# A change to a kernel

A Trainium2 kernel in Tile for eight cores. Each change is traced through the code before it is run; then its result is given, and at the end why.

## The inputs

From the reference program:

~~~python
kernel_name = 'mk_adj_preln_d1_adj_512_03c6d8'
_drawn_inputs = setup_float32
def setup_float32(seed: int = 0):
    np.random.seed(seed)
    _w = jnp.asarray
    def _rec_inputs():
        import jax
        import jax.numpy as jnp
        _gk = jax.random.key(0)
        x = 7.34e-05 + 1 * jax.random.normal(jax.random.fold_in(_gk, 1), (16, 1024, 512), jnp.float32)
        _w = (1.0 + jnp.arange(1024, dtype=jnp.float32)) ** -0.5
        _w = _w / _w.mean()
        _pij = jnp.clip(0.015625 * _w[:, None] * _w[None, :], 0.0, 1.0)
        _a = jax.random.uniform(jax.random.fold_in(_gk, 2), (1024, 1024)) < _pij
        _a = jnp.logical_or(_a, jnp.swapaxes(_a, -1, -2))
        _a = jnp.logical_or(_a, jnp.eye(1024, dtype=bool))
        _af = _a.astype(jnp.float32)
        adj = _af
        return x, adj
    x, adj = _rec_inputs()
    def _L0_gnn_setup():
        import jax, jax.numpy as jnp
        import numpy as np
        B, N, D, H = (16, 1025, 512, 8)
        LN_EPS = 1e-05
        def _make_mask(key, n):
            n_proto = n - 1
            adj = jax.random.bernoulli(key, 0.03, (n_proto, n_proto)).astype(jnp.float32)
            adj = jnp.clip(adj + adj.T + jnp.eye(n_proto, dtype=jnp.float32), 0.0, 1.0)
            mask = jnp.zeros((n, n), dtype=jnp.float32)
            mask = mask.at[0, :].set(1.0).at[:, 0].set(1.0)
            mask = mask.at[1:, 1:].set(adj)
            return mask
        key = jax.random.key(0)
        ks = jax.random.split(key, 7)
        s = 1.0 / np.sqrt(D)
        return {'x': jax.random.normal(ks[0], (B, N, D), dtype=jnp.float32), 'w_qkv': jax.random.uniform(ks[1], (D, 3 * D), dtype=jnp.float32, minval=-s, maxval=s), 'w_proj': jax.random.uniform(ks[2], (D, D), dtype=jnp.float32, minval=-s, maxval=s), 'b_proj': jnp.zeros((D,), dtype=jnp.float32), 'ln_gamma': jnp.ones((D,), dtype=jnp.float32), 'ln_beta': jnp.zeros((D,), dtype=jnp.float32), 'attn_mask': _make_mask(ks[3], N)}
    _L0_gnn_all = _L0_gnn_setup()
    _L0_gnn_in = {k: v for k, v in _L0_gnn_all.items() if k in ('w_qkv', 'w_proj', 'b_proj', 'ln_gamma', 'ln_beta', )}
    del _L0_gnn_all
    return {
        "x": x,
        "adj": adj,
        "L0_gnn_w_qkv": _L0_gnn_in["w_qkv"],
        "L0_gnn_w_proj": _L0_gnn_in["w_proj"],
        "L0_gnn_b_proj": _L0_gnn_in["b_proj"],
        "L0_gnn_ln_gamma": _L0_gnn_in["ln_gamma"],
        "L0_gnn_ln_beta": _L0_gnn_in["ln_beta"],
    }
def setup_float32(seed=0):
    import zlib
    import numpy as np
    out = dict(_drawn_inputs(seed))
    spreads = {'L0_gnn_b_proj': (0.0, 0.1), 'L0_gnn_ln_gamma': (1.0, 0.2), 'L0_gnn_ln_beta': (0.0, 0.1)}
    factors = {}
    for name, (base, spread) in spreads.items():
        noise = np.random.default_rng([zlib.crc32(name.encode()), seed]).standard_normal(out[name].shape)
        drawn = base * np.exp(spread * noise) if base else spread * noise
        out[name] = jnp.asarray(drawn.astype(out[name].dtype))
    for name, factor in factors.items():
        out[name] = (out[name] * factor).astype(out[name].dtype)
    return out
def setup_inputs():
    return {k: jnp.asarray(v).astype(jnp.bfloat16) for k, v in setup_float32(0).items()}
~~~

## The kernel

This version passes the check below.

~~~python
from contextlib import ExitStack
import concourse.bass as bass
import concourse.tile as tile
from concourse import mybir
from concourse.kernels.custom_comms.mesh import tile_mesh_allgather_device
from concourse.libnrt import ArmIdentity
from concourse.replica_groups import get_dma_mask_from_physical
BF = mybir.dt.bfloat16
F32 = mybir.dt.float32
I32 = mybir.dt.int32
ALU = mybir.AluOpType
ACTF = mybir.ActivationFunctionType
ET = mybir.EngineType
P = 128
N = 1024
D = 512
H = 8
NB = 2
EPS = 1e-5
PREFIX = "L0_gnn_"
CHUNKS = [(0, 0, 512), (0, 512, 512), (1, 0, 256), (1, 256, 256), (1, 512, 128), (1, 640, 128), (1, 768, 128), (1, 896, 128)]
LAT = 150
QLEAD = -8
VLEAD = -1
GS = 1
PK0 = 2
PKL = 2
PST = 2
PST2 = 2
POOL_MT = (0, 1, 2, 3)
ORDER = (0, 4, 1, 5, 2, 6, 3, 7)
BUFS = dict(T=3, r=2, P=24, E=6, z=3, o=4, z2=3, osb=4, ot=3)
def input_shard_spec():
    return {"x": (("core_a", "core_b", "hbm"), None, None)}
class Buf:
    def __init__(self, tag, make):
        self.tag, self.make, self.users, self.t = tag, make, [], None
class Task:
    def __init__(self, key, opts, emit, deps=(), allocs=(), uses=(), score=False):
        self.key, self.opts, self.emit, self.score = key, opts, emit, score
        self.allocs = list(allocs)
        self.deps = [d for d in deps if d is not None]
        for b in uses:
            b.users.append(self)
        self.end = self.start = self.eng = None
def plan(tasks, bufs, pre):
    ring, free = {}, {"PE": 0, "ACT": 0, "DVE": 0, "POOL": 0, "SP": 0}
    waiting, order = list(tasks), []
    pe_score = [False]
    for b in pre:
        ring.setdefault(b.tag, []).append(b)
    t = 0
    def slot(tag, ahead=0):
        r = ring.setdefault(tag, [])
        i = len(r) + ahead - bufs.get(tag, 1)
        if i < 0:
            return 0
        if i >= len(r) or any(u.end is None for u in r[i].users):
            return None
        return max([u.end for u in r[i].users] + [0])
    def ready_at(k):
        m = 0
        for d in k.deps:
            if d.end is None:
                return None
            m = max(m, d.end + (0 if k.score and d.score else LAT))
        for b in k.allocs:
            a = slot(b.tag)
            if a is None:
                return None
            m = max(m, a + LAT)
        return m
    while waiting:
        progress = True
        while progress:
            progress = False
            cands = []
            for k in waiting:
                if all(free[e] > t for e, _ in k.opts):
                    continue
                a = ready_at(k)
                if a is not None and a <= t:
                    cands.append(k)
            cands.sort(key=lambda k: k.key)
            taken = set()
            for k in cands:
                es = [(e, d) for e, d in k.opts if free[e] <= t and e not in taken]
                if not es:
                    continue
                e, d = es[0]
                if e == "PE":
                    if k.score and not pe_score[0]:
                        nxt = None
                        for i in range(1, (GS if k.key < 96 else 1) + 1):
                            nxt = slot("T", i)
                            if nxt is None or nxt + LAT > t + 270 * i:
                                nxt = None
                                break
                        others = any(c is not k and not c.score and c.opts[0][0] == "PE" for c in cands)
                        if nxt is None and others:
                            continue
                    if not k.score and pe_score[0] and any(c.score for c in cands):
                        continue
                    if k.score != pe_score[0]:
                        d += 130
                        pe_score[0] = k.score
                if ready_at(k) is None or ready_at(k) > t:
                    continue
                taken.add(e)
                k.start, k.end, k.eng = t, t + d, e
                free[e] = t + d
                for b in k.allocs:
                    ring.setdefault(b.tag, []).append(b)
                order.append(k)
                waiting.remove(k)
                progress = True
        nxt = [f for f in free.values() if f > t]
        for k in waiting:
            a = ready_at(k)
            if a is not None and a > t:
                nxt.append(a)
        if not nxt:
            if waiting:
                raise RuntimeError("plan stuck")
            break
        t = min(nxt)
    return order
def careful(tc, ins, out):
    nc = tc.nc
    x, adj = ins["x"], ins["adj"]
    w_qkv, w_proj = ins[PREFIX + "w_qkv"], ins[PREFIX + "w_proj"]
    vin = [ins[PREFIX + n] for n in ("b_proj", "ln_gamma", "ln_beta")]
    with ExitStack() as es:
        const = es.enter_context(tc.sbuf_pool(name="f_const", bufs=1))
        work = es.enter_context(tc.sbuf_pool(name="f_work", bufs=2))
        dram = es.enter_context(tc.tile_pool(name="f_dram", bufs=1, space=bass.MemoryType.DRAM))
        ps_s = es.enter_context(tc.psum_pool(name="f_ps_s", bufs=2))
        ps_r = es.enter_context(tc.psum_pool(name="f_ps_r", bufs=1))
        mine = dram.tile([NB * N, D], BF, name="f_mine", addr_space="Local")
        every = dram.tile([8, NB * N, D], BF, name="f_every", addr_space="Local")
        ident = const.tile([P, P], BF, name="f_ident")
        nc.gpsimd.memset(ident[:], 1.0)
        nc.gpsimd.affine_select(out=ident[:], in_=ident[:], compare_op=ALU.is_equal, fill=0.0, base=0,
                                pattern=[[-1, P]], channel_multiplier=1)
        mhalf = const.tile([P, 1], F32, name="f_mhalf")
        nc.gpsimd.memset(mhalf[:], -0.5)
        wqkv = const.tile([P, 4, 3 * D], BF, name="f_wqkv")
        nc.sync.dma_start(out=wqkv[:], in_=w_qkv[:, :].rearrange("(k p) e -> p k e", p=P))
        wp = const.tile([P, 4, D], BF, name="f_wp")
        nc.sync.dma_start(out=wp[:], in_=w_proj[:, :].rearrange("(k p) e -> p k e", p=P))
        bb, gb, be = (const.tile([P, D], BF, name=f"f_vec{i}") for i in range(3))
        for t, v in zip((bb, gb, be), vin):
            nc.sync.dma_start(out=t[:], in_=v[None, :].to_broadcast([P, D]))
        def normalise(dst, src):
            st = work.tile([P, 6], F32, name="f_st", tag="f_st")
            mv = work.tile([P, 2], F32, name="f_mv", tag="f_mv")
            rs = work.tile([P, 1], F32, name="f_rs", tag="f_rs")
            nc.vector.bn_stats(out=st[:], in_=src)
            nc.vector.bn_aggr(out=mv[:], in_=st[:])
            nc.gpsimd.tensor_scalar(out=rs[:], in0=mv[:, 1:2], scalar1=EPS, scalar2=None, op0=ALU.add)
            nc.gpsimd.tensor_tensor(out=rs[:], in0=rs[:], in1=mhalf[:], op=ALU.pow)
            nc.vector.tensor_scalar(out=dst, in0=src, scalar1=mv[:, 0:1], scalar2=rs[:], op0=ALU.subtract, op1=ALU.mult)
        def flip(dst, src, n):
            for k in range(0, n, 4):
                pt = ps_r.tile([P, 4, P], BF, name="f_pt", tag="f_pt")
                for j in range(4):
                    nc.tensor.transpose(pt[:, j, :], src[:, (k + j) * P:(k + j + 1) * P], ident[:])
                nc.scalar.copy(out=dst[:, k:k + 4, :], in_=pt[:])
        for b in range(NB):
            hT = const.tile([P, 4, N], BF, name="f_hT", tag="f_hT")
            qT = const.tile([64, H, N], BF, name="f_qT", tag="f_qT")
            kT = const.tile([64, H, N], BF, name="f_kT", tag="f_kT")
            vt = const.tile([P, 8, D], BF, name="f_vt", tag="f_vt")
            for t in range(8):
                xt = work.tile([P, D], BF, name="f_x", tag="f_x")
                nc.sync.dma_start(out=xt[:], in_=x[b, t * P:(t + 1) * P, :])
                z = work.tile([P, D], BF, name="f_z", tag="f_z")
                normalise(z[:], xt[:])
                nc.vector.tensor_scalar(out=z[:], in0=z[:], scalar1=0.0, scalar2=None, op0=ALU.max)
                flip(hT[:, :, t * P:(t + 1) * P], z, 4)
            for h in range(H):
                for i, dst in ((0, qT), (1, kT)):
                    for half in range(2):
                        ps = ps_r.tile([P, 512], F32, name="f_psq", tag="f_ps")
                        c = i * D + h * 64
                        for k in range(4):
                            nc.tensor.matmul(ps[0:64, :], lhsT=wqkv[:, k, c:c + 64], rhs=hT[:, k, half * 512:half * 512 + 512],
                                             start=(k == 0), stop=(k == 3))
                        nc.vector.tensor_copy(out=dst[:, h, half * 512:half * 512 + 512], in_=ps[0:64, :])
            for t in range(8):
                ps = ps_r.tile([P, 512], F32, name="f_psv", tag="f_ps")
                for k in range(4):
                    nc.tensor.matmul(ps[:], lhsT=hT[:, k, t * P:(t + 1) * P], rhs=wqkv[:, k, 2 * D:3 * D],
                                     start=(k == 0), stop=(k == 3))
                nc.vector.tensor_copy(out=vt[:, t, :], in_=ps[:])
            for t in range(8):
                ar = work.tile([P, N], BF, name="f_adj", tag="f_adj")
                nc.sync.dma_start(out=ar[:], in_=adj[t * P:(t + 1) * P, :])
                drop = work.tile([P, N], F32, name="f_drop", tag="f_drop")
                nc.vector.tensor_scalar(out=drop[:], in0=ar[:], scalar1=0.0, scalar2=-3e38, op0=ALU.is_equal, op1=ALU.mult)
                osb = work.tile([P, D], BF, name="f_osb", tag="f_osb")
                for h in range(H):
                    S = ps_s.tile([P, N], F32, name="f_S", tag="f_S")
                    for half in range(2):
                        nc.tensor.matmul(S[:, half * 512:half * 512 + 512], lhsT=qT[:, h, t * P:(t + 1) * P],
                                         rhs=kT[:, h, half * 512:half * 512 + 512], start=True, stop=True)
                    sm = work.tile([P, N], F32, name="f_sm", tag="f_sm")
                    nc.vector.tensor_tensor(out=sm[:], in0=S[:], in1=drop[:], op=ALU.add)
                    mx = work.tile([P, 1], F32, name="f_mx", tag="f_mx")
                    nc.vector.tensor_reduce(out=mx[:], in_=sm[:], axis=mybir.AxisListType.X, op=ALU.max)
                    nc.vector.tensor_scalar(out=mx[:], in0=mx[:], scalar1=-0.125, scalar2=None, op0=ALU.mult)
                    pr = work.tile([P, N], BF, name="f_pr", tag="f_pr")
                    tot = work.tile([P, 1], F32, name="f_tot", tag="f_tot")
                    nc.scalar.activation(out=pr[:], in_=sm[:], func=ACTF.Exp, scale=0.125, bias=mx[:], accum_out=tot[:])
                    nc.vector.reciprocal(out=tot[:], in_=tot[:])
                    prT = work.tile([P, 8, P], BF, name="f_prT", tag="f_prT")
                    flip(prT, pr, 8)
                    po = ps_r.tile([P, 512], F32, name="f_po", tag="f_ps")
                    for m in range(8):
                        nc.tensor.matmul(po[:, 0:64], lhsT=prT[:, m, :], rhs=vt[:, m, h * 64:(h + 1) * 64],
                                         start=(m == 0), stop=(m == 7))
                    nc.vector.tensor_scalar(out=osb[:, h * 64:(h + 1) * 64], in0=po[:, 0:64], scalar1=tot[:], scalar2=None,
                                            op0=ALU.mult)
                ot = work.tile([P, 4, P], BF, name="f_ot", tag="f_ot")
                flip(ot, osb, 4)
                ps = ps_r.tile([P, 512], F32, name="f_psp", tag="f_ps")
                for k in range(4):
                    nc.tensor.matmul(ps[:], lhsT=ot[:, k, :], rhs=wp[:, k, :], start=(k == 0), stop=(k == 3))
                o = work.tile([P, D], BF, name="f_o", tag="f_o")
                nc.vector.tensor_tensor(out=o[:], in0=ps[:], in1=bb[:], op=ALU.add)
                z = work.tile([P, D], BF, name="f_z2", tag="f_z")
                normalise(z[:], o[:])
                xt = work.tile([P, D], BF, name="f_x2", tag="f_x")
                nc.sync.dma_start(out=xt[:], in_=x[b, t * P:(t + 1) * P, :])
                nc.vector.tensor_tensor(out=z[:], in0=z[:], in1=gb[:], op=ALU.mult)
                nc.vector.tensor_tensor(out=z[:], in0=z[:], in1=be[:], op=ALU.add)
                nc.vector.tensor_tensor(out=z[:], in0=z[:], in1=o[:], op=ALU.add)
                nc.vector.tensor_tensor(out=z[:], in0=z[:], in1=xt[:], op=ALU.add)
                nc.sync.dma_start(out=mine[b * N + t * P:b * N + (t + 1) * P, :], in_=z[:])
        tile_mesh_allgather_device(tc, every[:], mine[:], replica_groups=[list(range(8))])
        for r in range(8):
            for b in range(NB):
                nc.sync.dma_start(out=out[2 * r + b, :, :], in_=every[r, b * N:(b + 1) * N, :])
def kernel(tc, ins, outs):
    nc = tc.nc
    x, adj = ins["x"], ins["adj"]
    w_qkv, w_proj = ins[PREFIX + "w_qkv"], ins[PREFIX + "w_proj"]
    b_proj, gamma, beta = ins[PREFIX + "b_proj"], ins[PREFIX + "ln_gamma"], ins[PREFIX + "ln_beta"]
    out = outs[0]
    place = {}
    for k in range(512):
        a = ArmIdentity(k, n=512)
        place[(k // 128, a.logical)] = a.pa
    def route(k, arm, rank):
        base = arm.logical - arm.logical % 8
        src, dst = place[(k // 128, base + rank)], place[(k // 128, base)]
        return dst, get_dma_mask_from_physical(src.phys, dst.phys)
    outer = ExitStack()
    keep = outer.enter_context(tc.sbuf_pool(name="keep", bufs=1))
    with ExitStack() as es:
        const = es.enter_context(tc.sbuf_pool(name="const", bufs=1))
        work = es.enter_context(tc.sbuf_pool(name="work", bufs=2))
        small = es.enter_context(tc.sbuf_pool(name="small", bufs=6))
        dram = es.enter_context(tc.tile_pool(name="dram", bufs=1, space=bass.MemoryType.DRAM))
        ps_s = es.enter_context(tc.psum_pool(name="ps_s", bufs=BUFS["T"]))
        ps_r = es.enter_context(tc.psum_pool(name="ps_r", bufs=BUFS["r"]))
        land = [dram.tile([8, nn, D], BF, name=f"land{i}", addr_space="Local") for i, (_, _, nn) in enumerate(CHUNKS)]
        flags = keep.tile([P, 8, 1], F32, name="flags")
        verdict = keep.tile([P, 1], I32, name="verdict")
        cc = es.enter_context(
            tc.collective(replica_groups=[list(range(8))], shared_outs=[z[:] for z in land] + [flags[:]],
                          sems=len(CHUNKS) + 1)
        )
        es.enter_context(tc.manual_schedule(engines={ET.PE, ET.Activation, ET.DVE, ET.Pool, ET.SP}))
        engs = {"PE": nc.tensor, "ACT": nc.scalar, "DVE": nc.vector, "POOL": nc.gpsimd, "SP": nc.sync}
        tasks = []
        def task(*a, **k):
            t = Task(*a, **k)
            tasks.append(t)
            return t
        def wbuf(tag, shape, dt=BF):
            return Buf(tag, lambda: work.tile(shape, dt, name=tag, tag=tag, bufs=BUFS[tag]))
        def rbuf(shape, dt=F32):
            return Buf("r", lambda: ps_r.tile(shape, dt, name="r", tag="r"))
        def cbuf(tag, shape):
            return Buf(tag, lambda: const.tile(shape, BF, name=tag, tag=tag))
        def arrival(ns):
            k = Task(0, [], None)
            k.end = ns
            return k
        ident = const.tile([P, P], BF, name="ident")
        nc.gpsimd.memset(ident[:], 1.0)
        nc.gpsimd.affine_select(
            out=ident[:], in_=ident[:], compare_op=ALU.is_equal, fill=0.0, base=0,
            pattern=[[-1, P]], channel_multiplier=1,
        )
        mhalf = const.tile([P, 4], F32, name="mhalf")
        nc.gpsimd.memset(mhalf[:], -0.5)
        xs, xin = [[], []], [[], []]
        def load_x(b, q, eng, ns):
            t = const.tile([P, 2, D], BF, name=f"x{b}_{q}")
            eng.dma_start(out=t[:], in_=x[b, 256 * q:256 * q + 256, :].rearrange("(t p) d -> p t d", p=P))
            xs[b] += [t[:, 0, :], t[:, 1, :]]
            a = arrival(ns)
            xin[b] += [a, a]
        wq, win = [None] * 3, [None] * 3
        def load_w(i, eng, ns):
            wq[i] = const.tile([P, 4, D], BF, name=f"w{i}")
            eng.dma_start(out=wq[i][:], in_=w_qkv[:, i * D:(i + 1) * D].rearrange("(k p) e -> p k e", p=P))
            win[i] = arrival(ns)
        adjs, adjin, adjbuf = [], [], []
        for q in range(4):
            load_x(0, q, nc.scalar if q % 2 else nc.sync, 2900 + 700 * q)
        load_w(1, nc.sync, 7200)
        load_w(0, nc.scalar, 8600)
        pre = []
        for nt in range(4):
            b = wbuf("P", [P, N])
            b.t = b.make()
            pre.append(b)
            nc.sync.dma_start(out=b.t[:], in_=adj[nt * P:(nt + 1) * P, :])
            adjs.append(b.t[:])
            adjin.append(arrival(9400 + 750 * nt))
            adjbuf.append(b)
        load_w(2, nc.sync, 13500)
        adjb = cbuf("hT1", [P, 4, N])
        adjb.t = adjb.make()
        pre.append(adjb)
        nc.sync.dma_start(out=adjb.t[:], in_=adj[512:1024, :].rearrange("(t p) m -> p t m", p=P))
        for t in range(4):
            adjs.append(adjb.t[:, t, :])
            adjin.append(arrival(16500))
            adjbuf.append(adjb)
        for q in range(4):
            load_x(1, q, nc.sync, 18000 + 800 * q)
        wp = const.tile([P, 4, D], BF, name="wp")
        nc.sync.dma_start(out=wp[:], in_=w_proj[:, :].rearrange("(k p) e -> p k e", p=P))
        wpin = arrival(23000)
        vecs = []
        for nm, v in (("bb", b_proj), ("gb", gamma), ("be", beta)):
            t = const.tile([P, D], BF, name=nm)
            nc.sync.dma_start(out=t[:], in_=v[None, :].to_broadcast([P, D]))
            vecs.append(t)
        bb, gb, be = vecs
        vin = arrival(24000)
        units, stream = [], []
        turns = [(ci, p) for ci in range(len(CHUNKS)) for p in range(4)]
        for ci, p in turns:
            b, n0, nn = CHUNKS[ci]
            g = 512 // nn
            mts = {1: ORDER, 2: (0, 1, 4, 5, 2, 3, 6, 7), 4: tuple(range(8))}[g]
            u = dict(ci=ci, b=b, n0=n0, nn=nn, p=p, P={}, first=len(stream))
            stream += [(u, list(mts[i:i + g])) for i in range(0, 8, g)]
            u["last"] = len(stream) - 1
            units.append(u)
        def need(b, p, half):
            return min(u["first"] for u in units if u["b"] == b and u["p"] == p and (u["n0"] >= 512) == (half == 1))
        hT = [Buf("hT0", lambda: const.tile([P, 4, N], BF, name="hT0", tag="hT0")), cbuf("hT1", [P, 4, N])]
        maskT = const.tile([P, 8, N], I32, name="maskT")
        vt = [const.tile([P, 8, H, 65], BF, name=f"v{b}") for b in range(NB)]
        for b in range(NB):
            nc.gpsimd.memset(vt[b][:, :, :, 64:65], 1.0)
        def rstd(dst, var, n):
            ve = small.tile([P, n], F32, name="ve", tag=f"ve{n}")
            nc.gpsimd.tensor_scalar(out=ve[:], in0=var, scalar1=EPS, scalar2=None, op0=ALU.add)
            nc.gpsimd.tensor_tensor(out=dst, in0=ve[:], in1=mhalf[:, 0:n], op=ALU.pow)
        def copy(e, dst, src):
            if e == "ACT":
                nc.scalar.copy(out=dst, in_=src)
            else:
                nc.vector.tensor_copy(out=dst, in_=src)
        hin = {}
        lnst = {}
        EV = -1000
        def ln(b, t, key):
            q = (b, t // 2)
            def stats(e):
                if t % 2 == 0:
                    lnst[q] = (small.tile([P, 2, 6], F32, name="st", tag="st"),
                               small.tile([P, 2, 2], F32, name="mv", tag="mv"),
                               small.tile([P, 2], F32, name="rs", tag="rs"))
                st, mv, rs = lnst[q]
                nc.vector.bn_stats(out=st[:, t % 2, :], in_=xs[b][t])
                nc.vector.bn_aggr(out=mv[:, t % 2, :], in_=st[:, t % 2, :])
            s = task(key, [("DVE", 820)], stats, deps=[xin[b][t], hin.get(("s", b, t - 1))])
            hin[("s", b, t)] = s
            if t % 2 == 0:
                return
            def rs_(e):
                rstd(lnst[q][2][:], lnst[q][1][:, :, 1], 2)
            r = task(key - 50, [("POOL", 950)], rs_, deps=[s])
            for tt in (t - 1, t):
                zb, pb = wbuf("z", [P, D]), rbuf([P, 4, P], BF)
                def app(e, tt=tt, zb=zb):
                    st, mv, rs = lnst[q]
                    nc.vector.tensor_scalar(
                        out=zb.t[:], in0=xs[b][tt], scalar1=mv[:, tt % 2, 0:1], scalar2=rs[:, tt % 2:tt % 2 + 1],
                        op0=ALU.subtract, op1=ALU.mult)
                def tr(e, zb=zb, pb=pb):
                    for k in range(4):
                        nc.tensor.transpose(pb.t[:, k, :], zb.t[:, k * P:(k + 1) * P], ident[:])
                def ev(e, tt=tt, pb=pb):
                    dst = hT[b].t[:, :, tt * P:(tt + 1) * P]
                    if e == "ACT":
                        nc.scalar.activation(out=dst, in_=pb.t[:], func=ACTF.Relu)
                    else:
                        nc.vector.tensor_scalar(out=dst, in0=pb.t[:], scalar1=0.0, scalar2=None, op0=ALU.max)
                z = task(key - 20, [("DVE", 330)], app, deps=[r], allocs=[zb])
                x_ = task(key, [("PE", 430 if b == 0 else 270)], tr, deps=[z], allocs=[pb], uses=[zb])
                hin[(b, tt)] = task(EV + key, [("ACT", 480), ("DVE", 350)], ev, deps=[x_, hin.get((b, 0))],
                                    allocs=[hT[b]] if tt == 0 else [], uses=[pb])
                def xb(e, tt=tt):
                    engs[e].tensor_tensor(out=xs[b][tt], in0=xs[b][tt], in1=be[:], op=ALU.add)
                hin[("x", b, tt)] = task(need(b, 3, 0) + tt, [("POOL", 1110), ("DVE", 340)], xb, deps=[z, vin])
        d1 = need(1, 0, 0)
        for t in range(8):
            ln(0, t, -200 + t)
        for t in range(8):
            ln(1, t, d1 - 30 + 2 * t)
        mrd = {}
        for mt in range(8):
            for g in range(2):
                pb = rbuf([P, 4, P], BF)
                key = ORDER.index(mt) - 2 if g == 0 else need(0, 0, 1) - 12 + mt
                def tr(e, mt=mt, g=g, pb=pb):
                    for j in range(4):
                        nc.tensor.transpose(pb.t[:, j, :], adjs[4 * g + j][:, mt * P:(mt + 1) * P], ident[:])
                def ev(e, mt=mt, g=g, pb=pb):
                    dst = maskT[:, mt, g * 512:(g + 1) * 512].rearrange("p (a b) -> p a b", a=4)
                    if mt in POOL_MT:
                        nc.vector.tensor_scalar(out=dst, in0=pb.t[:], scalar1=0.0, scalar2=None, op0=ALU.not_equal)
                    else:
                        nc.vector.tensor_scalar(out=dst, in0=pb.t[:], scalar1=0.0, scalar2=-1.0,
                                                op0=ALU.not_equal, op1=ALU.mult)
                a = task(key, [("PE", 270)], tr, deps=[adjin[4 * g + j] for j in range(4)], allocs=[pb],
                         uses=[adjbuf[4 * g + j] for j in range(4)])
                mrd[(mt, g)] = task(EV + key, [("DVE", 600)], ev, deps=[a], uses=[pb])
        qk, qkb = {}, {}
        for b in range(NB):
            for p in range(4):
                for which, half in ((1, 0), (0, 0), (1, 1), (0, 1)):
                    pb, ob = rbuf([P, 512]), cbuf(f"qk{which}{p}{half}", [P, 512])
                    n = need(b, p, 0 if which else half)
                    key = n + QLEAD + (4 if which and half else 0)
                    def mm(e, b=b, p=p, which=which, half=half, pb=pb):
                        for k in range(4):
                            nc.tensor.matmul(pb.t[:], lhsT=wq[which][:, k, p * P:(p + 1) * P],
                                             rhs=hT[b].t[:, k, half * 512:half * 512 + 512], start=(k == 0), stop=(k == 3))
                    def ev(e, pb=pb, ob=ob):
                        copy(e, ob.t[:], pb.t[:])
                    a = task(key, [("PE", 1060)], mm, deps=[win[which]] + [hin[(b, 4 * half + i)] for i in range(4)],
                             allocs=[pb], uses=[hT[b]])
                    qk[(b, p, which, half)] = task(EV + key, [("DVE", 620), ("ACT", 480)], ev, deps=[a], allocs=[ob], uses=[pb])
                    qkb[(b, p, which, half)] = ob
        vrd = {}
        for b in range(NB):
            for p in range(4):
                for g in range(2):
                    pb = rbuf([P, 4, P])
                    key = need(b, p, 0) + VLEAD + 2 * g
                    def mm(e, b=b, p=p, g=g, pb=pb):
                        for i in range(4):
                            for k in range(4):
                                nc.tensor.matmul(pb.t[:, i, :], lhsT=hT[b].t[:, k, (4 * g + i) * P:(4 * g + i + 1) * P],
                                                 rhs=wq[2][:, k, p * P:(p + 1) * P], start=(k == 0), stop=(k == 3))
                    def ev(e, b=b, p=p, g=g, pb=pb):
                        copy(e, vt[b][:, 4 * g:4 * g + 4, 2 * p:2 * p + 2, 0:64],
                             pb.t[:].rearrange("p m (h d) -> p m h d", h=2))
                    a = task(key, [("PE", 1060)], mm, deps=[win[2]] + [hin[(b, 4 * g + i)] for i in range(4)],
                             allocs=[pb], uses=[hT[b]])
                    vrd[(b, p, g)] = task(EV + key, [("DVE", 620), ("ACT", 480)], ev, deps=[a], uses=[pb])
        prev = None
        for s, (u, mts) in enumerate(stream):
            b, n0, nn, p, ci = u["b"], u["n0"], u["nn"], u["p"], u["ci"]
            g, qh = len(mts), n0 // 512
            T = Buf("T", lambda: ps_s.tile([P, 2, 512], F32, name="T", tag="T"))
            E, Pt = wbuf("E", [P, 512, 2]), wbuf("P", [P, 512, 2])
            khs = sorted({mt // 4 for mt in mts})
            def sc(e, b=b, p=p, n0=n0, nn=nn, qh=qh, mts=mts, T=T):
                qb = qkb[(b, p, 0, qh)].t
                for i, mt in enumerate(mts):
                    kb = qkb[(b, p, 1, mt // 4)].t
                    mo = (mt % 4) * P
                    for a in range(2):
                        r = slice(64 * a, 64 * a + 64)
                        nc.tensor.matmul(T.t[:, a, i * nn:(i + 1) * nn], lhsT=kb[r, mo:mo + P],
                                         rhs=qb[r, n0 % 512:n0 % 512 + nn], start=True, stop=True)
            def ex(e, T=T, E=E):
                nc.scalar.activation(out=E.t[:].rearrange("p n a -> p a n"), in_=T.t[:], func=ACTF.Exp, scale=0.125)
            prev = task(s, [("PE", 270)], sc, deps=[prev, qk[(b, p, 0, qh)]] + [qk[(b, p, 1, h)] for h in khs],
                        allocs=[T], uses=[qkb[(b, p, 0, qh)]] + [qkb[(b, p, 1, h)] for h in khs], score=True)
            x_ = task(s, [("ACT", 905)], ex, deps=[prev], allocs=[E], uses=[T])
            runs = []
            for i, mt in enumerate(mts):
                if runs and (mt in POOL_MT) == runs[-1][2]:
                    runs[-1][1] = i + 1
                else:
                    runs.append([i, i + 1, mt in POOL_MT])
            for ri, (i0, i1, pl) in enumerate(runs):
                def mk(e, E=E, Pt=Pt, i0=i0, i1=i1, pl=pl, mts=mts, n0=n0, nn=nn):
                    w = slice(i0 * nn, i1 * nn)
                    o_, i_ = (z.t[:].rearrange("p n a -> p (n a)").bitcast(I32)[:, w] for z in (Pt, E))
                    m = maskT[:, mts[i0]:mts[i0] + i1 - i0, n0:n0 + nn]
                    if i1 - i0 == 1:
                        m = m[:, 0, :]
                    else:
                        o_, i_ = (z.rearrange("p (g n) -> p g n", n=nn) for z in (o_, i_))
                    engs[e].tensor_tensor(out=o_, in0=i_, in1=m, op=ALU.mult if pl else ALU.bitwise_and)
                n = (i1 - i0) * nn
                mtask = task(s, [("POOL", 100 + 2 * n)] if pl else [("DVE", 70 + 1.05 * n)], mk,
                             deps=[x_, u["P"][mts[0]][2] if ri else None] + [mrd[(mt, qh)] for mt in mts[i0:i1]], allocs=[Pt] if ri == 0 else [], uses=[E])
                for i in range(i0, i1):
                    u["P"][mts[i]] = (Pt, i * nn, mtask)
        recips = const.tile([P, NB, 8, H], F32, name="recips")
        ones = const.tile([P, P], BF, name="ones")
        nc.gpsimd.memset(ones[:], 1.0)
        allnorms = []
        for ci, (b, n0, nn) in enumerate(CHUNKS):
            nt = nn // P
            us = [u for u in units if u["ci"] == ci]
            osb = Buf("osb", lambda: work.tile([P, 4, D], BF, name="osb", tag="osb", bufs=BUFS["osb"]))
            ysb = osb
            norms = []
            for u in us:
                for hs in ((0, 1),) if nt < 4 else ((0,), (1,)):
                    pb = rbuf([P, 512])
                    nh, h0 = len(hs), 2 * u["p"] + hs[0]
                    key = u["last"] + 2
                    def av(e, u=u, hs=hs, pb=pb, b=b, nt=nt):
                        for t in range(nt):
                            for j, a in enumerate(hs):
                                c = 65 * (t * len(hs) + j)
                                for i, mt in enumerate(ORDER):
                                    Pt, off, _ = u["P"][mt]
                                    nc.tensor.matmul(pb.t[:, c:c + 65],
                                                     lhsT=Pt.t[:, off + t * P:off + (t + 1) * P, a],
                                                     rhs=vt[b][:, mt, 2 * u["p"] + a, :], start=(i == 0), stop=(i == 7))
                    def nm(e, h0=h0, nh=nh, pb=pb, nt=nt, osb=osb, b=b, n0=n0):
                        o4 = pb.t[:, 0:65 * nt * nh].rearrange("p (t h e) -> p t h e", t=nt, h=nh)
                        r = recips[:, b, n0 // P:n0 // P + nt, h0:h0 + nh]
                        nc.vector.reciprocal(out=r, in_=o4[:, :, :, 64])
                        dst = osb.t[:, 0:nt, h0 * 64:(h0 + nh) * 64].rearrange("p t (h e) -> p t h e", h=nh)
                        nc.vector.tensor_tensor(out=dst, in0=o4[:, :, :, 0:64],
                                                in1=r[:, :, :, None].to_broadcast([P, nt, nh, 64]), op=ALU.mult)
                    x_ = task(key, [("PE", 270 * nt * nh)], av,
                              deps=[u["P"][m][2] for m in range(8)] + [vrd[(b, u["p"], g)] for g in range(2)],
                              allocs=[pb], uses=list({id(u["P"][m][0]): u["P"][m][0] for m in range(8)}.values()))
                    norms.append(task(EV + key, [("DVE", 280 + 70 * nt * nh)], nm, deps=[x_] + norms[:1],
                                      allocs=[osb] if not norms else [], uses=[pb]))
            allnorms += norms
            ys = []
            for t in range(nt):
                pb, ot, pc, ob, z2 = rbuf([P, 4, P], BF), wbuf("ot", [P, 4, P]), rbuf([P, 512]), wbuf("o", [P, D]), wbuf("z2", [P, D])
                key = us[-1]["last"] + (2 + PST * t if nn == 512 else (PK0 if ci < 4 else PKL) + PST2 * t)
                sm = {}
                def pa(e, t=t, pb=pb, osb=osb):
                    for k in range(4):
                        nc.tensor.transpose(pb.t[:, k, :], osb.t[:, t, k * P:(k + 1) * P], ident[:])
                def pae(e, pb=pb, ot=ot):
                    copy(e, ot.t[:], pb.t[:])
                def pp(e, ot=ot, pc=pc):
                    for k in range(4):
                        nc.tensor.matmul(pc.t[:], lhsT=ot.t[:, k, :], rhs=wp[:, k, :], start=(k == 0), stop=(k == 3))
                def po(e, pc=pc, ob=ob):
                    nc.vector.tensor_tensor(out=ob.t[:], in0=pc.t[:], in1=bb[:], op=ALU.add)
                def st(e, ob=ob, sm=sm):
                    sm["st"] = small.tile([P, 6], F32, name="st2", tag="st2")
                    sm["mv"] = small.tile([P, 2], F32, name="mv2", tag="mv2")
                    sm["rs"] = small.tile([P, 1], F32, name="rs2", tag="rs2")
                    nc.vector.bn_stats(out=sm["st"][:], in_=ob.t[:])
                    nc.vector.bn_aggr(out=sm["mv"][:], in_=sm["st"][:])
                def rs(e, sm=sm):
                    rstd(sm["rs"][:], sm["mv"][:, 1:2], 1)
                    sm["nm"] = small.tile([P, 1], F32, name="nm2", tag="nm2")
                    nc.gpsimd.tensor_scalar(out=sm["nm"][:], in0=sm["mv"][:, 0:1], scalar1=sm["rs"][:], scalar2=-1.0,
                                            op0=ALU.mult, op1=ALU.mult)
                def zz(e, ob=ob, z2=z2, sm=sm):
                    if e == "ACT":
                        nc.scalar.activation(out=z2.t[:], in_=ob.t[:], func=ACTF.Identity, scale=sm["rs"][:], bias=sm["nm"][:])
                    else:
                        nc.vector.tensor_scalar(out=z2.t[:], in0=ob.t[:], scalar1=sm["rs"][:], scalar2=sm["nm"][:],
                                                op0=ALU.mult, op1=ALU.add)
                def zg(e, z2=z2):
                    nc.vector.tensor_tensor(out=z2.t[:], in0=z2.t[:], in1=gb[:], op=ALU.mult)
                def ox(e, ob=ob, b=b, i=n0 // P + t):
                    engs[e].tensor_tensor(out=ob.t[:], in0=ob.t[:], in1=xs[b][i], op=ALU.add)
                def yy(e, t=t, ob=ob, z2=z2, ysb=ysb):
                    engs[e].tensor_tensor(out=ysb.t[:, t, :], in0=z2.t[:], in1=ob.t[:], op=ALU.add)
                a1 = task(key, [("PE", 270)], pa, deps=norms, allocs=[pb], uses=[osb])
                a2 = task(EV + key, [("DVE", 350), ("ACT", 480)], pae, deps=[a1], allocs=[ot], uses=[pb])
                a3 = task(key, [("PE", 1060)], pp, deps=[a2, wpin], allocs=[pc], uses=[ot])
                a4 = task(EV + key, [("DVE", 620)], po, deps=[a3, vin], allocs=[ob], uses=[pc])
                a5 = task(key, [("DVE", 820)], st, deps=[a4], uses=[ob])
                a6 = task(key - 500, [("POOL", 1050)], rs, deps=[a5])
                a7 = task(key, [("DVE", 330), ("ACT", 480)], zz, deps=[a6], allocs=[z2], uses=[ob])
                a8 = task(key, [("DVE", 340)], zg, deps=[a7], uses=[z2])
                a9 = task(key, [("DVE", 340), ("POOL", 1110)][:1 if ci > 2 else 2], ox, deps=[a7, hin[("x", b, n0 // P + t)]], uses=[ob])
                ys.append(task(key, [("DVE", 340), ("POOL", 1110)][:1 if ci > 2 else 2], yy, deps=[a8, a9], uses=[ob, z2]))
            def ship(e, ci=ci, b=b, n0=n0, nn=nn, nt=nt, ysb=ysb):
                y = ysb.t
                ld = land[ci]
                slot = cc.sems[ci]
                own = out[b, n0:n0 + nn, :].rearrange("(t p) d -> p t d", p=P)
                others = out.rearrange("(r b) n d -> b r n d", b=2)[b, 1:8, n0:n0 + nn, :].rearrange("r (a n) d -> a r (n d)", a=16)
                src = ld[1:8].rearrange("r (a n) d -> a r (n d)", a=16)
                for k, arm in enumerate(tc.SwitchCoreId([ET.Pool, ET.SP], n=512)):
                    rank = arm.logical % 8
                    if rank:
                        pa, m = route(k, arm, rank)
                        cc.remote_dma(
                            ld[rank].rearrange("(t p) d -> p t d", p=P), y[:, 0:nt, :],
                            remote_sem=slot, pid=pa.pnc, routing_id=pa.rid, dma_engine_mask=m)
                    else:
                        cc.wait_entry_barrier(synchronizes=[ld[:]])
                        inc = sum(route(k, arm, r)[1].bit_count() for r in range(1, 8))
                        cc.wait_inc(slot, inc, acquire=[ld[:]])
                        nc.sync.dma_start(out=own, in_=y[:, 0:nt, :])
                        nc.sync.dma_start(out=others, in_=src)
            sh = task(us[-1]["last"] + 6, [("POOL", 1500)], ship, deps=ys)
            ysb.users.append(sh)
        okt = const.tile([P, 1], BF, name="okt")
        okf = const.tile([P, 1], F32, name="okf")
        fb_ = rbuf([P, 1])
        def ck1(e):
            flat = recips[:].rearrange("p b t h -> p (b t h)")
            lo = const.tile([P, NB * 8 * H], BF, name="lo")
            hi = const.tile([P, NB * 8 * H], BF, name="hi")
            nc.vector.tensor_scalar(out=lo[:], in0=flat, scalar1=1e-20, scalar2=None, op0=ALU.is_ge)
            nc.vector.tensor_scalar(out=hi[:], in0=flat, scalar1=1e20, scalar2=None, op0=ALU.is_le)
            nc.vector.tensor_tensor(out=lo[:], in0=lo[:], in1=hi[:], op=ALU.mult)
            nc.vector.tensor_reduce(out=okt[:], in_=lo[:], axis=mybir.AxisListType.X, op=ALU.min)
        def ck2(e):
            nc.tensor.matmul(fb_.t[:], lhsT=ones[:], rhs=okt[:], start=True, stop=True)
        def ck3(e):
            nc.vector.tensor_scalar(out=okf[:], in0=fb_.t[:], scalar1=float(P), scalar2=None, op0=ALU.is_ge)
        def ck4(e):
            cc.remote_dma_broadcast_einops(flags[:], okf[:], remote_sem=cc.sems[len(CHUNKS)],
                                           repeat="R p f -> S p R f")
            cc.wait_inc(cc.sems[len(CHUNKS)], 16, acquire=[flags[:]])
        def ck5(e):
            nc.vector.tensor_reduce(out=verdict[:], in_=flags[:].rearrange("p r f -> p (r f)"),
                                    axis=mybir.AxisListType.X, op=ALU.min)
        LATE = len(stream)
        c1 = task(LATE + 3, [("DVE", 900)], ck1, deps=allnorms)
        c2 = task(LATE + 3, [("PE", 200)], ck2, deps=[c1], allocs=[fb_])
        c3 = task(EV, [("DVE", 150)], ck3, deps=[c2], uses=[fb_])
        c4 = task(LATE, [("POOL", 1000)], ck4, deps=[c3])
        task(10 * LATE, [("DVE", 150)], ck5, deps=[c4] + ys)
        order = plan(tasks, BUFS, pre)
        for k in order:
            for b in k.allocs:
                b.t = b.make()
            k.emit(k.eng)
    good = nc.values_load(verdict[0:1, 0:1], min_val=0, max_val=1)
    with tc.If(good == 0):
        careful(tc, ins, out)
    outer.close()
~~~

## The check

Each version is built for the chip and then run in the instruction-level simulator with its race detector on. The run must end, and the outputs must be finite and agree with the reference within bounds. A version can fail by a data race, a semaphore race, a deadlock, NaN or inf, wrong values, a read of memory that it has not written, or a refusal by the build. The simulator fills memory that was never written with NaN and refuses most reads of bytes that still belong to an earlier tile. Tile gives a tile its slot at its first write; tiles of one tag take their slots in the order in which the code first writes them, while other ready work may be reordered; a deadlock over slots is found when the kernel is built. The race detector takes semaphore waits and drains, with what follows from them, as order. Queue order serves between TensorE's matmuls and transposes, except in the row-tile case below; on another engine it does not order a compute instruction's write after an earlier compute instruction's read, whatever the distance. It also counts as data races, when nothing orders them, two engines on one PSUM bank and 32-partition quadrant, reads included; two matmuls from different row tiles of one tiling mode into one bank and quadrant; and two Pool instructions in which different Q7 cores both read or both write the same 16 partitions, the cores being counted from each operand's start partition. A wait on an engine's compute instruction covers its earlier compute instructions. Most reads of SBUF or PSUM bytes last written under another tensor's name are refused, padding included.

## Change 1, to the kernel above

~~~diff
--- before.py
+++ after.py
@@ -309,27 +309,31 @@
             eng.dma_start(out=wq[i][:], in_=w_qkv[:, i * D:(i + 1) * D].rearrange("(k p) e -> p k e", p=P))
             win[i] = arrival(ns)
         adjs, adjin, adjbuf = [], [], []
-        for q in range(4):
-            load_x(0, q, nc.scalar if q % 2 else nc.sync, 2900 + 700 * q)
-        load_w(1, nc.sync, 7200)
-        load_w(0, nc.scalar, 8600)
         pre = []
-        for nt in range(4):
+        def load_adj(nt, eng, ns):
             b = wbuf("P", [P, N])
             b.t = b.make()
             pre.append(b)
-            nc.sync.dma_start(out=b.t[:], in_=adj[nt * P:(nt + 1) * P, :])
+            eng.dma_start(out=b.t[:], in_=adj[nt * P:(nt + 1) * P, :])
             adjs.append(b.t[:])
-            adjin.append(arrival(9400 + 750 * nt))
+            adjin.append(arrival(ns))
             adjbuf.append(b)
-        load_w(2, nc.sync, 13500)
+        load_x(0, 0, nc.sync, 2900)
+        load_x(0, 1, nc.scalar, 3600)
+        for nt in range(4):
+            load_adj(nt, nc.scalar if nt % 2 else nc.sync, 4400 + 720 * nt)
+        load_w(1, nc.sync, 8000)
+        load_w(0, nc.scalar, 9500)
+        load_x(0, 2, nc.sync, 10300)
+        load_x(0, 3, nc.scalar, 11000)
+        load_w(2, nc.sync, 12500)
         adjb = cbuf("hT1", [P, 4, N])
         adjb.t = adjb.make()
         pre.append(adjb)
         nc.sync.dma_start(out=adjb.t[:], in_=adj[512:1024, :].rearrange("(t p) m -> p t m", p=P))
         for t in range(4):
             adjs.append(adjb.t[:, t, :])
-            adjin.append(arrival(16500))
+            adjin.append(arrival(15500))
             adjbuf.append(adjb)
         for q in range(4):
             load_x(1, q, nc.sync, 18000 + 800 * q)
@@ -417,7 +421,12 @@
             ln(0, t, -200 + t)
         for t in range(8):
             ln(1, t, d1 - 30 + 2 * t)
-        mrd = {}
+        mrd, binary = {}, []
+        for t in range(8):
+            def nz(e, t=t):
+                engs[e].tensor_scalar(out=adjs[t], in0=adjs[t], scalar1=0.0, scalar2=None, op0=ALU.not_equal)
+            binary.append(task(-190 + t if t < 4 else need(0, 0, 1) - 20 + t, [("DVE", 330), ("POOL", 1100)][::1 if t < 4 else -1], nz,
+                               deps=[adjin[t]], uses=[adjbuf[t]]))
         for mt in range(8):
             for g in range(2):
                 pb = rbuf([P, 4, P], BF)
@@ -427,14 +436,14 @@
                         nc.tensor.transpose(pb.t[:, j, :], adjs[4 * g + j][:, mt * P:(mt + 1) * P], ident[:])
                 def ev(e, mt=mt, g=g, pb=pb):
                     dst = maskT[:, mt, g * 512:(g + 1) * 512].rearrange("p (a b) -> p a b", a=4)
-                    if mt in POOL_MT:
-                        nc.vector.tensor_scalar(out=dst, in0=pb.t[:], scalar1=0.0, scalar2=None, op0=ALU.not_equal)
+                    one = 1.0 if mt in POOL_MT else -1.0
+                    if e == "ACT":
+                        nc.scalar.activation(out=dst, in_=pb.t[:], func=ACTF.Copy, scale=one)
                     else:
-                        nc.vector.tensor_scalar(out=dst, in0=pb.t[:], scalar1=0.0, scalar2=-1.0,
-                                                op0=ALU.not_equal, op1=ALU.mult)
-                a = task(key, [("PE", 270)], tr, deps=[adjin[4 * g + j] for j in range(4)], allocs=[pb],
+                        nc.vector.tensor_scalar(out=dst, in0=pb.t[:], scalar1=one, scalar2=None, op0=ALU.mult)
+                a = task(key, [("PE", 270)], tr, deps=[binary[4 * g + j] for j in range(4)], allocs=[pb],
                          uses=[adjbuf[4 * g + j] for j in range(4)])
-                mrd[(mt, g)] = task(EV + key, [("DVE", 600)], ev, deps=[a], uses=[pb])
+                mrd[(mt, g)] = task(EV + key, [("ACT", 480), ("DVE", 600)], ev, deps=[a], uses=[pb])
         qk, qkb = {}, {}
         for b in range(NB):
             for p in range(4):
~~~

### Trace

1. Hunks in order.
 - Hunk 1, loads: `load_adj` replaces the inline adjacency loop. The queue order becomes x0_0, x0_1, adj 0-3 alternating between SP and ACT, w1, w0, x0_2, x0_3, w2, then adjb. Touched: tag "P" slots 0-3, the `pre` list and arrival estimates.
 - Hunk 2, `binary`: eight new tasks apply `not_equal` 0.0 in place on `adjs[t]`, on DVE or POOL, and join the users of `adjbuf[t]`.
 - Hunk 3, mask eviction: `ev` multiplies by `one` on ACT (Copy with scale) or DVE. The transposes depend on `binary`, and the task's opts gain ACT.

2. Indices after the reordered loads. `xs[b] +=` and `xin[b] +=` rely on q ascending. For b=0 the calls are q=0,1, then 2,3, so `xs[0][4]` is still rows 512-639. `load_adj` runs nt=0..3 and fills `adjs[0..3]` before the adjb loop appends 4..7. `wq[1]`, `wq[0]` and `wq[2]` are stored by index. Nothing shifts.

3. Slots for the P tiles. `b.make()` and the DMA come in order nt=0,1,2,3, on SP, ACT, SP, ACT. First writes of one tag take slots in code order, so different queues do not matter. `pre` holds four P buffers and then adjb, as before, so `ring["P"]` starts at length 4 and `ring["hT1"]` at 1. No tile is added, so no space is needed.

4. The arrival numbers 4400+720*nt, 8000, 9500 and so on are only estimates inside `plan`. Could an early estimate let an engine read before the DMA lands? The instructions are emitted in program order with the DMA first, and Tile generates the semaphores for the true dependency. An estimate affects only what `plan` decides, the planned times, the order and the engine of a task, and not the true dependency.

5. The new `nz`, with t bound by default argument: `engs[e].tensor_scalar(out=adjs[t], in0=adjs[t], ... op0=ALU.not_equal)`. For t=0 the AP is a whole [128,1024] bf16 tile. For t=4..7 it is `adjb.t[:, t, :]`, also [128,1024]. Both are in SBUF, so POOL is allowed. `[::1 if t < 4 else -1]` reverses the option list for t>=4, and `emit(k.eng)` passes "DVE" or "POOL", both keys of `engs`.
 Could in-place operation in a two-port DVE mode corrupt data? The hazard on the Trainium skill's VectorE page is partial overlap. Here input and output addresses are identical, so each port writes back only positions it read itself.
 On POOL, core k reads and writes its own 16 partitions of one operand starting at partition 0, so no two cores touch the same group.

6. Order around `nz`. Writer before: the DMA. Reader after: the transposes `adjs[4 * g + j][:, mt * P:(mt + 1) * P]`. Their deps are `binary[4 * g + j]` for j=0..3, so `plan` places all four nz before the first transpose of that g in emission order. Tile then sees a RAW from DVE/POOL to PE. Reuse after: `uses=[adjbuf[t]]` adds nz to the buffer's users, so `slot("P")` and `slot("hT1")` wait for it too.

7. Mask values. After nz the data is exactly 0.0 or 1.0 in bf16. The transpose preserves it. For mt in (0,1,2,3) `one` is 1.0 and int32 gets 0 or 1, used by `ALU.mult` on POOL. For mt=4..7 it is -1.0 and int32 gets 0 or -1, all bits set, used by `bitwise_and`. The product -1.0*0.0 is -0.0, which converts to 0. These equal the former masks.

8. Legality of the ACT eviction: input bf16 in PSUM, output int32 in SBUF, func Copy, scale an immediate. The Trainium skill's ScalarE page says ACTIVATE computes func(scale*in+bias) and that a multiply by a constant and a copy run there; Copy is in every table set. An int32 output is not listed explicitly. It is a 4-byte SBUF write of exact integers, so rounding is immaterial. The integer conversion is a small residual risk, not a demonstrated fault.

9. PSUM. `rbuf([P, 4, P], BF)` takes 1 KiB, padded to a bank. T takes 3 tiles of 2 banks and r takes 2 banks: 8 in all, unchanged. Does ACT reading pb meet PE writing the same bank? The next r tile in that slot waits for release by `ev`, which is in pb's users. Two live r tiles sit in different banks. One `ev` is done by one engine only, so ACT and DVE do not share pb.
 `maskT` is written by ACT and DVE in disjoint slices and is read through `mrd` deps by the mask tasks.

10. Can `plan` get stuck through r and hT1? The first eviction of `ln(1, 0)` allocates hT1, so it needs all users of adjb ended: nz 4..7 and the eight g=1 transposes. If two ln(1) transposes held both r slots first, the g=1 transposes could never start. Numbers: `need(0,0,1)` = 32 and d1 = 64. nz 4..7 have keys 16..19, g=1 transposes 20..27, ln(1) stats 34 and up, ln(1) transposes 34 and up.
 nz is ready at 15500+150, x1 data only at 18000+150. nz has the lower key on DVE and may also use POOL, so all four start no later than the first ln(1) stats. The chain stats 820 twice, rstd 950, app 330 then leaves the g=1 transposes ready first. With an r slot free both kinds become candidates and the lower key wins. The cycle does not form.

11. The same question at the start: ln(0) transposes have keys from -200, g=0 transposes -2..5, nz 0..3 -190..-187. Evictions for ln(0) need only hT0, which is free, and mask evictions need no allocation. Each r holder therefore drains. The P ring reuses entry 0 at the 21st stream P tile; its users are nz 0 and the g=0 transposes, which need only arrivals and r slots.

12. One more r holder: b=1 qk evictions allocate `qk...` tags still used by b=0 scores, while AV also needs r. Could the shifted timing issue two such matmuls too early? The keys, from 56 upward, place them behind the b=0 AVs that are ready, and the diff alters neither their keys nor their deps. It does move work from DVE to ACT, so the planned times move. Whether `plan` raises "plan stuck" cannot be settled fully by hand; nothing printed forces it.

13. Small tiles: `st`, `mv`, `rs` in `ln` have 6 slots. The four ln(0) pairs finish before ln(1) runs far, and ln(1) adds four, so the later arrival of x0_2 and x0_3 creates no cycle.

14. Weighing. The riskiest new access is the in-place rewrite of `adjs[t]` between the DMA and the transposes; it is closed by `deps=[binary[4 * g + j] for j in range(4)]` and by `uses=[adjbuf[t]]`. Mask values are unchanged and banks stay separate. What remains is the int32 ACT output and a planner stall under shifted times, neither shown by the code. The forecast is a pass.

Verdict before the run: it passes the check (chance of passing: 85 in 100).

### Result

The version was refused by the build.

~~~text
AssertionError: tensor_scalar on nc.gpsimd: op0=not_equal and op1=bypass must each be one of bypass, add, subtract, mult, max, min, is_equal, is_gt, is_ge, is_le, is_lt, the Pool engine's TENSOR_SCALAR op set (neuron-cc: NCC_IXCG966 "Instruction engine check failed (Pool)"; a bit-vector op pair is a Vector-engine-only form there, NCC_IBIR766). not_equal and the bit-vector ops run on nc.vector.tensor_scalar; divide, pow, mod and abs_max on neither engine's tensor_scalar
~~~

## Trying a fix

The message refuses a `tensor_scalar` on `nc.gpsimd` with `op0=not_equal` and `op1=bypass`, because `not_equal` is outside Pool's op set. The only such call is in `nz`, which change 1 added: `engs[e].tensor_scalar(..., scalar2=None, op0=ALU.not_equal)`. Each `nz` task lists DVE and POOL, so `plan` may give one to POOL; `k.emit("POOL")` then reaches `nc.gpsimd`. The older `not_equal` evictions named `nc.vector`. The other Pool `tensor_scalar` calls, in `rstd`, `rs` and `normalise`, use add or mult, which are listed. A repair can supply the same 0/1 test in listed ops. Comparing with zero twice does so: the first `is_equal` gives 1 for zero, and the second inverts it. Dropping the POOL option would discard the change's balancing and alter the plan.

~~~diff
--- before.py
+++ after.py
@@ -425,5 +425,6 @@
         for t in range(8):
             def nz(e, t=t):
-                engs[e].tensor_scalar(out=adjs[t], in0=adjs[t], scalar1=0.0, scalar2=None, op0=ALU.not_equal)
+                engs[e].tensor_scalar(out=adjs[t], in0=adjs[t], scalar1=0.0, scalar2=0.0,
+                                      op0=ALU.is_equal, op1=ALU.is_equal)
             binary.append(task(-190 + t if t < 4 else need(0, 0, 1) - 20 + t, [("DVE", 330), ("POOL", 1100)][::1 if t < 4 else -1], nz,
                                deps=[adjin[t]], uses=[adjbuf[t]]))
~~~

Both operations are in the printed Pool set and give exact 0.0 or 1.0 on either engine. The failing call runs only after `plan` has returned, and the patch alters no task, so a stuck plan is excluded. No tile, slot or access pattern changes. What the refusal could still hide is the ACT Copy with int32 output, or a slot or race fault of the new order. These are modest risks, so a pass is expected. Chance of passing: 86 in 100.

The patched version passed the check.

The run confirms that Pool's `tensor_scalar` takes the `is_equal` pair and that the new order, the ACT Copy into int32 and the mask values pass the check; it was not run on a chip. Which engine took each `nz` is not shown. The patch cures the fault for the check. It keeps the 0/1 tile, both engine options and both eviction branches, so it gives up no overlap and no part of the change.

## Why change 1 failed

The deciding rule comes from the message: on Pool, memory that the engine can reach is not enough, since the operation itself has to be in its `tensor_scalar` set. Before the change the fixed `nc.vector` calls protected the comparison. By the planned times the first refused tile is t = 0: it is ready at 4400 + 150 = 4550, while DVE runs the second ln(0) stats from 4020 to 4840 and POOL is idle.

On a chip. The build refuses this version, so no program exists and nothing reaches a chip.

The trace in hindsight. Step 5 went wrong. It quoted the `nz` line, closed the legality question with "Both are in SBUF, so POOL is allowed." and then worked out that t >= 4 reverses the options. Only the memory was tested; that Pool accepts the operation was assumed.

The printed code gave a warning, though not the rule. In the kernel before the change `is_equal` appears on Pool only inside `affine_select`, a different instruction, and no comparison goes through `nc.gpsimd.tensor_scalar`. That made this pairing new and untried.

Step 14 named the in-place rewrite as the riskiest access but closed it with its order alone. Its two residual doubts were misplaced: the int32 ACT output and the planner stall. The patched version keeps the ACT Copy line unchanged, and the same keys, options and deps, and it passed. The refusal itself already excluded the stall, since tasks are emitted only after `plan` has returned.

Step 12 also slips: with d1 = 64 and `QLEAD = -8`, the 56 is right for the first qk keys, but this does not by itself place them behind every b=0 AV: the last two b=0 units give their AVs keys 57 and 65. Steps 10 and 11 misstate the first keys of the ln transposes, which are created only at odd t: they are 36 for b=1 and -199 for b=0, not 34 and -200. The order argued there does not change.

To carry over. When a change lets a `tensor_scalar` run on either Vector or Pool, check its operation against the Pool engine's own op set as well as the operands' memory. For `tensor_scalar`, `not_equal` is Vector only, while `is_equal` is accepted on both.
